# Two-layer graph network: masked cosine attention, then adjacency aggregation, both layer-normalised

A Trainium2 kernel in raw Bass, and a series of changes to it. Each change is traced through the code, then its result is given.

For each of 8 graphs the kernel computes masked attention over 8 row tiles, an ELU with residual and a layer norm, then multiplies by the adjacency matrix and a weight and normalises again. Each engine runs its own stream of steps: in step `j` it finishes graph `j - 1` (`old`), runs the attention of graph `j` (`own`) and prepares graph `j + 1` (`next`). Tensor passes transposes and small products through four PSUM banks in the order of `plan`; `ring_full` counts filled items and `bank_free` counts emptied banks. Scalar writes the high parts and vector or gpsimd the low parts of the operands of the three-term products, gpsimd does other elementwise work, and sync issues the DMAs. Semaphores with counts derived from `j` give the order across streams and, where needed, within one engine.

## The inputs

The reference program's inputs, by name, type and shape:

~~~text
x: float32 [8, 1024, 128]
adj: float32 [8, 1024, 1024]
L0_gnn_W_a: float32 [128, 128]
L0_gnn_bias: float32 [1, 128]
L1_gnn_weight: float32 [128, 128]
L1_gnn_bias: float32 [128]
~~~

## The kernel

This version passes the check below.

~~~python
from contextlib import ExitStack
import concourse.bass as bass
from concourse import mybir
F32 = mybir.dt.float32
F32R = mybir.dt.float32r
BF16 = mybir.dt.bfloat16
ALU = mybir.AluOpType
ACT = mybir.ActivationFunctionType
P = 128
SLOPE = -0.2
MASKED = -2.0 ** 126
TOP = 3.0e38
EPS = 1e-5
OLD, NEXT, OWN = "old", "next", "own"
class Step:
    def __init__(self, j, parity, old=True, next=True, own=True):
        self.j, self.parity, self.old, self.next, self.own = j, parity, old, next, own
class Ring:
    BANKS = 4
    def __init__(self, plan):
        self.plan = plan
        self.first = [item for part, item in plan if part == NEXT]
        self.old = sum(part == OLD for part, _ in plan)
    def place(self, step, item):
        if step is None:
            return self.first.index(item), 0
        has = {OWN: step.own, OLD: step.old, NEXT: step.next}
        index = [it for part, it in self.plan if has[part]].index(item)
        if not step.old:
            return len(self.first) + index, 0
        lacking = self.old if step.own else self.old + len(self.first)
        return len(self.first) - lacking + index, step.j
    def number(self, step, item):
        index, j = self.place(step, item)
        return j * len(self.plan) + index
    def bank(self, step, item):
        return self.place(step, item)[0] % self.BANKS
    def turn(self, step, item):
        index, j = self.place(step, item)
        return j * (len(self.plan) // self.BANKS) + index // self.BANKS
def gnn_kernel(nc, x, adj, w_a, bias0, weight, bias1, out):
    B, N, F = x.shape
    T = N // P
    HT = T // 2
    HN = N // 2
    QT = T // 4
    QN = N // 4
    CH = 2
    NCH = T // CH
    def halves(part, name, *which):
        return [(part, (name,) + which + (g,)) for g in range(2)]
    plan = (
        halves(OLD, "pT", T - 1) + [(OLD, ("h", 2))] + halves(OLD, "adjT", 0) + halves(NEXT, "xT")
        + [(OLD, ("h", 3))] + halves(OWN, "pT", 0) + halves(NEXT, "xp")
        + halves(OWN, "pT", 1) + halves(NEXT, "xpT")
        + halves(OWN, "pT", 2) + halves(NEXT, "y") + halves(OLD, "adjT", 1)
        + halves(OWN, "pT", 3) + [(OWN, ("h", 0))] + halves(OLD, "adjT", 2) + halves(OLD, "adjT", 3)
        + halves(OWN, "pT", 4) + halves(NEXT, "xsT") + halves(OLD, "adjT", 4) + halves(OLD, "adjT", 5)
        + [(OWN, ("h", 1))] + halves(OWN, "pT", 5) + [(OLD, ("w", 0))] + halves(OLD, "adjT", 6) + halves(OLD, "adjT", 7)
        + halves(OWN, "pT", 6) + [(OLD, ("w", 1))]
    )
    ring = Ring(plan)
    split = Ring([entry for entry in plan if entry[1][0] in ("pT", "adjT", "xsT")])
    with ExitStack() as ctx:
        def sb(name, shape, dt=F32):
            return ctx.enter_context(nc.sbuf_tensor(name, shape, dt))
        def psum(name, shape, dt=F32):
            return ctx.enter_context(nc.psum_tensor(name, shape, dt))
        def sem(name):
            return ctx.enter_context(nc.semaphore(name))
        adj_nat = sb("adj_nat", [P, 2, NCH, CH, N])
        adj_hi = sb("adj_hi", [P, 2, T, QN], F32R)
        adj_lo = sb("adj_lo", [P, 2, T, QN], F32R)
        p_hi = sb("p_hi", [P, 2, T, QN], F32R)
        p_lo = sb("p_lo", [P, 2, T, QN], F32R)
        score = sb("score", [P, 2, N])
        maskadd = sb("maskadd", [P, 2, N], BF16)
        x_nat = sb("x_nat", [P, 2, T, F])
        x_hi = sb("x_hi", [P, T, F], F32R)
        x_lo = sb("x_lo", [P, T, F], F32R)
        xp_t = sb("xp_t", [P, T, P])
        xp = sb("xp", [P, T, F])
        gram = sb("gram", [P, F])
        xs_hi = sb("xs_hi", [P, 2, N], F32R)
        xs_lo = sb("xs_lo", [P, 2, N], F32R)
        h_t = sb("h_t", [P, 2, QN])
        exp_h = sb("exp_h", [P, HT, F])
        u_t = sb("u_t", [P, HN])
        y = sb("y", [P, T, F])
        x1_hi = sb("x1_hi", [P, T, F], F32R)
        x1_lo = sb("x1_lo", [P, T, F], F32R)
        z = sb("z", [P, T, F])
        stats = sb("stats", [P, T, 6])
        mv = sb("mv", [P, T, 2])
        mv2 = sb("mv2", [P, T, 2])
        var_eps = sb("var_eps", [P, 2, T])
        neg_mean = sb("neg_mean", [P, HT])
        shift = sb("shift", [P, HT])
        rstd = sb("rstd", [P, T])
        rstd2 = sb("rstd2", [P, T])
        magsq = sb("magsq", [P, T])
        rmag = sb("rmag", [P, T])
        neg_max = sb("neg_max", [P, 2, T])
        neg_part = sb("neg_part", [P, 2])
        total = sb("total", [P, 2, T])
        rtotal = sb("rtotal", [P, T])
        neg_half = sb("neg_half", [P, T])
        ident = sb("ident", [P, P])
        wa_sb = sb("wa_sb", [F, F])
        w1_sb = sb("w1_sb", [F, F])
        b0_sb = sb("b0_sb", [P, F])
        b1_sb = sb("b1_sb", [P, F])
        s_ps = psum("s_ps", [P, 2, 512])
        banks = psum("banks", [P, Ring.BANKS, 512])
        h_bank = psum("h_bank", [P, 512])
        u_bank = psum("u_bank", [P, 512])
        h_ps = h_bank[:, 0:QN]
        u_ps = u_bank[:, 0:QN]
        gram_ps = u_bank[:, QN:QN + F]
        const_in = sem("const_in")
        adj_in = [sem(f"adj_in{c}") for c in range(NCH)]
        x_in = [sem(f"x_in{g}") for g in range(2)]
        out_done = [sem(f"out_done{g}") for g in range(2)]
        setup = sem("setup")
        ring_full, hi_ready = sem("ring_full"), sem("hi_ready")
        bank_free = [sem(f"bank_free{b}") for b in range(Ring.BANKS)]
        score_full = sem("score_full")
        relu_ready = sem("relu_ready")
        mask_ready = sem("mask_ready")
        lrelu_ready = sem("lrelu_ready")
        negv_half, negv_ready = sem("negv_half"), sem("negv_ready")
        p_ready = sem("p_ready")
        h_full, ht_ready = sem("h_full"), sem("ht_ready")
        gram_full, gram_ready = sem("gram_full"), sem("gram_ready")
        u_full, ut_ready = sem("u_full"), sem("ut_ready")
        xhi_ready, xlo_ready = sem("xhi_ready"), sem("xlo_ready")
        exph_ready = sem("exph_ready")
        high_added, x_used = sem("high_added"), sem("x_used")
        stat1_ready, rstd1_ready = sem("stat1_ready"), sem("rstd1_ready")
        x1_ready, x1hi_ready, x1lo_ready = sem("x1_ready"), sem("x1hi_ready"), sem("x1lo_ready")
        z_ready = sem("z_ready")
        stat2_ready, rstd2_ready = sem("stat2_ready"), sem("rstd2_ready")
        out_ready = [sem(f"out_ready{g}") for g in range(2)]
        rmag_ready, xs_ready, xs_split = sem("rmag_ready"), sem("xs_ready"), sem("xs_split")
        rtotal_ready, y_ready = sem("rtotal_ready"), sem("y_ready")
        half_stats1, half_stats2 = sem("half_stats1"), sem("half_stats2")
        eps1_ready, eps2_ready = sem("eps1_ready"), sem("eps2_ready")
        mean_negated, shift_ready = sem("mean_negated"), sem("shift_ready")
        def steps(eng, one_step):
            one_step(Step(0, 0, old=False))
            with eng.Fori(0, (B - 2) // 2) as k:
                for u in range(2):
                    one_step(Step(k * 2 + (1 + u), (1 + u) % 2))
            one_step(Step(B - 1, (B - 1) % 2, next=False))
            one_step(Step(B, B % 2, next=False, own=False))
        met = {"sp": sem("met_sp"), "pool": sem("met_pool"), "dve": sem("met_dve")}
        def hold(eng, name):
            eng.sem_inc(met[name], 1)
        def wait_full(eng, step, item):
            eng.wait_ge(ring_full, ring.number(step, item) + 1)
            return banks[:, ring.bank(step, item)]
        def wait_taken(eng, step, *items, into=None):
            last = {ring.bank(step, item): item for item in items}
            for bank, item in last.items():
                if into is None or bank != ring.bank(step, into):
                    eng.wait_ge(bank_free[bank], ring.turn(step, item) + 1)
        def freed(step, item):
            return bank_free[ring.bank(step, item)]
        def tiles_of(src, n):
            return src[:, 0:n * P].rearrange("p (t f) -> p t f", t=n)
        def p_place(part, i, g):
            return part[:, (i // QT) % 2, g * HT:(g + 1) * HT, (i % QT) * P:(i % QT + 1) * P]
        block = ctx.enter_context(nc.Block())
        @block.sync
        def _(sp):
            def load_adj(c, j, parity):
                sp.dma_start(adj_nat[:, parity, c], adj[j, c * CH * P:(c + 1) * CH * P, :]
                             .rearrange("(t p) m -> p t m", p=P)).then_inc(adj_in[c], 16)
            def load_x(g, j, parity):
                sp.dma_start(x_nat[:, parity, g * HT:(g + 1) * HT], x[j, g * HN:(g + 1) * HN, :]
                             .rearrange("(t p) f -> p t f", p=P)).then_inc(x_in[g], 16)
            load_x(0, 0, 0)
            load_x(1, 0, 0)
            sp.dma_start(wa_sb[:], w_a).then_inc(const_in, 16)
            sp.dma_start(w1_sb[:], weight).then_inc(const_in, 16)
            sp.dma_start(b0_sb[:], bias0.broadcast_to([P, F])).then_inc(const_in, 16)
            sp.dma_start(b1_sb[:], bias1.rearrange("(a f) -> a f", a=1).broadcast_to([P, F])).then_inc(const_in, 16)
            for c in range(NCH):
                load_adj(c, 0, 0)
            def one_step(st):
                def next_adj(c):
                    if not st.next:
                        return
                    if st.old:
                        sp.wait_ge(ring_full, ring.number(st, ("adjT", CH * c + CH - 1, 1)) + 1)
                        hold(sp, "sp")
                    sp.wait_ge(mask_ready, st.j * T + (CH * c + 1))
                    hold(sp, "sp")
                    load_adj(c, st.j + 1, 1 - st.parity)
                def store(half):
                    if not st.old:
                        return
                    sp.wait_ge(out_ready[half], st.j)
                    hold(sp, "sp")
                    sp.dma_start(out[st.j - 1, half * HN:(half + 1) * HN, :].rearrange("(t p) f -> p t f", p=P),
                                 z[:, half * HT:(half + 1) * HT]).then_inc(out_done[half], 16)
                for g in range(2):
                    if st.next:
                        if st.old:
                            sp.wait_ge(xlo_ready, st.j * 2)
                            hold(sp, "sp")
                        else:
                            sp.wait_ge(ring_full, ring.number(None, ("xT", g)) + 1)
                        load_x(g, st.j + 1, 1 - st.parity)
                for c in range(NCH - 1):
                    next_adj(c)
                store(0)
                next_adj(NCH - 1)
                store(1)
            steps(sp, one_step)
            for half in range(2):
                sp.wait_ge(out_done[half], 16 * (B + 1))
        @block.tensor
        def _(pe):
            def opened(step, item):
                turn = ring.turn(step, item)
                if step is not None and step.old or turn > 0:
                    pe.wait_ge(bank_free[ring.bank(step, item)], turn)
                return banks[:, ring.bank(step, item)]
            def transposes(dst, tiles):
                for t, tile in enumerate(tiles):
                    mm = pe.transpose(dst[:, t * P:(t + 1) * P], tile, ident[:])
                mm.then_inc(ring_full, 1)
            def prep_xT(step, j, parity, g):
                dst = opened(step, ("xT", g))
                pe.wait_ge(x_in[g], (j + 1) * 16)
                transposes(dst, [x_nat[:, parity, g * HT + t, :] for t in range(HT)])
            def prep_xp(step, g):
                dst = opened(step, ("xp", g))
                wait_taken(pe, step, ("xT", g), into=("xp", g))
                for t in range(HT):
                    mm = pe.matmul(dst[:, t * F:(t + 1) * F], xp_t[:, g * HT + t, :], wa_sb[:], start=True, stop=True)
                mm.then_inc(ring_full, 1)
            def prep_gram(step):
                wait_taken(pe, step, ("xp", 0), ("xp", 1))
                for t in range(T):
                    mm = pe.matmul(gram_ps, xp[:, t, :], xp[:, t, :], start=(t == 0), stop=(t == T - 1))
                mm.then_inc(gram_full, 1)
            def prep_xpT(step, g):
                dst = opened(step, ("xpT", g))
                wait_taken(pe, step, ("xp", g), into=("xpT", g))
                transposes(dst, [xp[:, g * HT + t, :] for t in range(HT)])
            def prep_y(step, j):
                pe.wait_ge(gram_ready, j + 1)
                for g in range(2):
                    dst = opened(step, ("y", g))
                    wait_taken(pe, step, ("xpT", g), into=("y", g))
                    for t in range(HT):
                        mm = pe.matmul(dst[:, t * F:(t + 1) * F], xp_t[:, g * HT + t, :], gram[:], start=True, stop=True)
                    mm.then_inc(ring_full, 1)
            def prep_xsT(step, j):
                pe.wait_ge(xs_ready, j + 1)
                for g in range(2):
                    transposes(opened(step, ("xsT", g)), [xp[:, g * HT + t, :] for t in range(HT)])
            def transpose_adj(st, i):
                if not st.old:
                    return
                for g in range(2):
                    transposes(opened(st, ("adjT", i, g)),
                               [adj_nat[:, 1 - st.parity, i // CH, i % CH, m * P:(m + 1) * P]
                                for m in range(g * HT, (g + 1) * HT)])
            def scores(st, i, j):
                if i == 0:
                    pe.wait_ge(xs_split, j + 1)
                rows = slice(i * P, (i + 1) * P)
                for hf in range(2):
                    cols = slice(hf * HN, (hf + 1) * HN)
                    if st.old or i > 0:
                        pe.wait_ge((negv_half, negv_ready)[hf], j * T + i)
                    hi, lo = xs_hi[:, st.parity], xs_lo[:, st.parity]
                    pe.matmul(s_ps[:, hf], hi[:, rows], hi[:, cols], start=True, stop=False)
                    pe.matmul(s_ps[:, hf], hi[:, rows], lo[:, cols], start=False, stop=False)
                    pe.matmul(s_ps[:, hf], lo[:, rows], hi[:, cols], start=False, stop=True).then_inc(score_full, 1)
            def transpose_p(st, i, j):
                pe.wait_ge(p_ready, j * T + i + 1)
                for g in range(2):
                    transposes(opened(st, ("pT", i, g)),
                               [score[:, i % 2, m * P:(m + 1) * P] for m in range(g * HT, (g + 1) * HT)])
            def split_product(dst, stationary, moving):
                (s_hi, s_lo), (m_hi, m_lo) = stationary, moving
                for m in range(T):
                    pe.matmul(dst, s_hi[:, m, :], m_hi[:, m, :], start=(m == 0), stop=False)
                    pe.matmul(dst, s_hi[:, m, :], m_lo[:, m, :], start=False, stop=False)
                    mm = pe.matmul(dst, s_lo[:, m, :], m_hi[:, m, :], start=False, stop=(m == T - 1))
                return mm
            def attend(st, q, j, any_before):
                wait_taken(pe, st, ("pT", q * QT + QT - 1, 0), ("pT", q * QT + QT - 1, 1))
                if any_before:
                    pe.wait_ge(ht_ready, j * 4 + q)
                if q == 0:
                    pe.wait_ge(xlo_ready, j * 2 + 2)
                split_product(h_ps, (x_hi, x_lo), (p_hi[:, q % 2], p_lo[:, q % 2])).then_inc(h_full, 1)
            def transpose_h(st, j, q):
                pe.wait_ge(ht_ready, j * 4 + q + 1)
                transposes(opened(st, ("h", q)), [h_t[:, q % 2, t * P:(t + 1) * P] for t in range(QT)])
            def aggregate(st, j, q):
                if q == 0:
                    pe.wait_ge(x1lo_ready, j * 2 + 2)
                wait_taken(pe, st, ("adjT", q * QT + QT - 1, 0), ("adjT", q * QT + QT - 1, 1))
                if q >= 1:
                    pe.wait_ge(ut_ready, j * 4 + q)
                split_product(u_ps, (x1_hi, x1_lo), (adj_hi[:, q % 2], adj_lo[:, q % 2])).then_inc(u_full, 1)
            def project(st, j, half):
                dst = opened(st, ("w", half))
                pe.wait_ge(ut_ready, j * 4 + 2 * half + 2)
                for t in range(HT):
                    mm = pe.matmul(dst[:, t * F:(t + 1) * F], u_t[:, t * P:(t + 1) * P], w1_sb[:], start=True, stop=True)
                mm.then_inc(ring_full, 1)
            pe.wait_ge(setup, 3)
            pe.wait_ge(const_in, 64)
            prep_xT(None, 0, 0, 0)
            prep_xT(None, 0, 0, 1)
            prep_xp(None, 0)
            prep_xp(None, 1)
            prep_xpT(None, 0)
            prep_xpT(None, 1)
            prep_gram(None)
            prep_y(None, 0)
            prep_xsT(None, 0)
            def one_step(st):
                j, old, own, next = st.j, st.old, st.own, st.next
                for i in range(T):
                    if own:
                        scores(st, i, j)
                    if i == 1 and old:
                        transpose_h(st, j - 1, 3)
                    if i == 6 and own:
                        transpose_h(st, j, 1)
                    if own and i > 0:
                        transpose_p(st, i - 1, j)
                    if i == 0:
                        if old:
                            transpose_p(st, T - 1, j - 1)
                            transpose_h(st, j - 1, 2)
                            transpose_adj(st, 0)
                            attend(st, 3, j - 1, True)
                        if next:
                            for g in range(2):
                                prep_xT(st, j + 1, 1 - st.parity, g)
                    if i == 1 and next:
                        for g in range(2):
                            prep_xp(st, g)
                    if i == 2 and next:
                        prep_gram(st)
                        for g in range(2):
                            prep_xpT(st, g)
                    if i == 3:
                        if next:
                            prep_y(st, j + 1)
                        transpose_adj(st, 1)
                        if own:
                            attend(st, 0, j, old)
                    if i == 4 and own:
                        transpose_h(st, j, 0)
                    if i == 6 and old:
                        project(st, j - 1, 0)
                    if 4 <= i < T - 1:
                        if not own:
                            for t in range(2 * i - 6, 2 * i - 4):
                                transpose_adj(st, t)
                        if old:
                            aggregate(st, j - 1, i - 4)
                        if i == 5:
                            if own:
                                attend(st, 1, j, True)
                            if next:
                                prep_xsT(st, j + 1)
                        if own:
                            for t in range(2 * i - 6, 2 * i - 4):
                                transpose_adj(st, t)
                    if i == 7:
                        if old:
                            aggregate(st, j - 1, 3)
                            project(st, j - 1, 1)
                        if own:
                            attend(st, 2, j, True)
            steps(pe, one_step)
        @block.scalar
        def _(act):
            def take(step, item, dst):
                src = wait_full(act, step, item)
                nc.scalar.copy(dst, tiles_of(src, HT)).then_inc(freed(step, item), 1)
            def take_hi(step, item, dst):
                src = wait_full(act, step, item)
                nc.scalar.copy(dst, src if item[0] == "xsT" else tiles_of(src, HT)).then_inc(hi_ready, 1)
            def take_p(st, i, j, any_before):
                q = i // QT
                if i % QT == 0 and (any_before or q >= 2):
                    act.wait_ge(h_full, j * 4 + (q - 1))
                for g in range(2):
                    take_hi(st, ("pT", i, g), p_place(p_hi, i, g))
            def take_adj(st, i):
                if not st.old:
                    return
                if i % QT == 0 and i >= HT:
                    act.wait_ge(u_full, (st.j - 1) * 4 + (i // QT - 1))
                for g in range(2):
                    take_hi(st, ("adjT", i, g), p_place(adj_hi, i, g))
            def take_h(j, q):
                act.wait_ge(h_full, j * 4 + (q + 1))
                nc.scalar.copy(h_t[:, q % 2], h_ps).then_inc(ht_ready, 1)
            def take_u(j, q):
                act.wait_ge(u_full, j * 4 + (q + 1))
                nc.scalar.copy(u_t[:, (q % 2) * QN:(q % 2 + 1) * QN], u_ps).then_inc(ut_ready, 1)
            def take_gram(j):
                act.wait_ge(gram_full, j + 1)
                nc.scalar.copy(gram[:], gram_ps).then_inc(gram_ready, 1)
            def prep_xT(step, g):
                take(step, ("xT", g), xp_t[:, g * HT:(g + 1) * HT, :])
            def prep_xp(step, g):
                take(step, ("xp", g), xp[:, g * HT:(g + 1) * HT, :])
            def prep_xpT(step, g):
                take(step, ("xpT", g), xp_t[:, g * HT:(g + 1) * HT, :])
            def prep_xsT(step, parity):
                for g in range(2):
                    take_hi(step, ("xsT", g), xs_hi[:, parity, g * HN:(g + 1) * HN])
            def high_x(j, g, parity, any_before):
                if any_before:
                    if g == 0:
                        act.wait_ge(h_full, j * 4)
                    act.wait_ge(x_used, (j - 1) * 2 + (g + 1))
                tiles = slice(g * HT, (g + 1) * HT)
                nc.scalar.copy(x_hi[:, tiles], x_nat[:, parity, tiles]).then_inc(xhi_ready, 1)
            def store_norm(j):
                act.wait_ge(shift_ready, j + 1)
                for r in range(HT):
                    last = nc.scalar.activation(z[:, r, :], z[:, r, :], ACT.Identity, scale=rstd2[:, r:r + 1],
                                                bias=shift[:, r:r + 1])
                last.then_inc(out_ready[0], 1)
            def high_x1(j, g):
                act.wait_ge(x1_ready, j * 2 + (g + 1))
                tiles = slice(g * HT, (g + 1) * HT)
                nc.scalar.copy(x1_hi[:, tiles], y[:, tiles]).then_inc(x1hi_ready, 1)
            def exp_of_h(st, g):
                wait_taken(act, st, ("h", 2 * g), ("h", 2 * g + 1))
                nc.scalar.activation(exp_h[:], y[:, g * HT:(g + 1) * HT], ACT.Exp).then_inc(exph_ready, 1)
            prep_xT(None, 0)
            prep_xT(None, 1)
            prep_xp(None, 0)
            prep_xp(None, 1)
            prep_xpT(None, 0)
            prep_xpT(None, 1)
            take_gram(0)
            prep_xsT(None, 0)
            def one_step(st):
                j, old, own, next = st.j, st.old, st.own, st.next
                def exponentials(i):
                    if own:
                        act.wait_ge(negv_ready, j * T + i + 1)
                        nc.scalar.activation(score[:, i % 2], score[:, i % 2], ACT.Exp, scale=-1.0,
                                             bias=neg_max[:, st.parity, i:i + 1],
                                             accum_out=total[:, st.parity, i:i + 1]).then_inc(p_ready, 1)
                for i in range(T):
                    if own:
                        for hf in range(2):
                            act.wait_ge(score_full, j * (2 * T) + (2 * i + hf + 1))
                            nc.scalar.activation(score[:, i % 2, hf * HN:(hf + 1) * HN], s_ps[:, hf], ACT.Relu,
                                                 scale=SLOPE - 1.0).then_inc(relu_ready, 1)
                    if i == 0:
                        if old:
                            take_p(st, T - 1, j - 1, True)
                            take_adj(st, 0)
                        exponentials(i)
                        if old:
                            take_h(j - 1, 3)
                        if next:
                            for g in range(2):
                                prep_xT(st, g)
                    if i == 1:
                        if own:
                            take_p(st, 0, j, old)
                        if old:
                            exp_of_h(st, 1)
                        if own:
                            high_x(j, 0, st.parity, old)
                        if next:
                            for g in range(2):
                                prep_xp(st, g)
                        exponentials(i)
                    if i == 2:
                        if own:
                            high_x(j, 1, st.parity, old)
                            take_p(st, 1, j, old)
                        if next:
                            take_gram(j + 1)
                            for g in range(2):
                                prep_xpT(st, g)
                        exponentials(i)
                    if i == 3:
                        if own:
                            take_p(st, 2, j, old)
                        if old:
                            high_x1(j - 1, 0)
                        take_adj(st, 1)
                        exponentials(i)
                        if own:
                            take_h(j, 0)
                        if old:
                            high_x1(j - 1, 1)
                    if i >= 4:
                        if own:
                            take_p(st, i - 1, j, old)
                        if i < T - 1:
                            exponentials(i)
                        if old and own:
                            take_u(j - 1, i - 4)
                        if i == T - 1:
                            exponentials(i)
                    if i == 5:
                        if own:
                            take_h(j, 1)
                        if next:
                            prep_xsT(st, 1 - st.parity)
                    if 4 <= i < T - 1:
                        take_adj(st, 2 * i - 6)
                        if i == 6 and own:
                            exp_of_h(st, 0)
                        take_adj(st, 2 * i - 5)
                    if i >= 4 and old and not own:
                        take_u(j - 1, i - 4)
                    if i == 7:
                        if old:
                            store_norm(j - 1)
                        if own:
                            take_h(j, 2)
            steps(act, one_step)
        @block.gpsimd
        def _(pool):
            nc.gpsimd.memset(neg_half[:], -0.5).then_inc(setup, 1)
            nc.gpsimd.memset(ident[:], 0.0).then_inc(setup, 1)
            pool.wait_ge(setup, 2)
            nc.gpsimd.affine_select(out=ident[:], in_=ident[:], compare_op=ALU.not_equal, fill=1.0, base=0,
                                    pattern=[[-1, P]], channel_multiplier=1).then_inc(setup, 1)
            pool.wait_ge(const_in, 64)
            def scale_xp(step, j):
                wait_taken(pool, step, ("y", 1))
                nc.gpsimd.tensor_tensor(rmag[:], magsq[:], neg_half[:], ALU.pow).then_inc(rmag_ready, 1)
                pool.wait_ge(rmag_ready, j + 1)
                nc.gpsimd.tensor_tensor(xp[:], xp[:], rmag[:].unsqueeze(2).broadcast_to([P, T, F]), ALU.mult
                                        ).then_inc(xs_ready, 1)
            def inverse_std(stat_count, sems, counts, layer, tiles):
                stat_ready, eps_ready, done = sems
                mean_var, inv = ((mv, rstd), (mv2, rstd2))[layer]
                pool.wait_ge(stat_ready, stat_count)
                hold(pool, "pool")
                nc.gpsimd.tensor_scalar(var_eps[:, layer, tiles], mean_var[:, tiles, 1], EPS, 1.0, ALU.add, ALU.mult
                                        ).then_inc(eps_ready, 1)
                pool.wait_ge(eps_ready, counts)
                nc.gpsimd.tensor_tensor(inv[:, tiles], var_eps[:, layer, tiles], neg_half[:, tiles], ALU.pow
                                        ).then_inc(done, 1)
            def inverse_std0(j):
                inverse_std(j * 2 + 2, (stat1_ready, eps1_ready, rstd1_ready), j + 1, 0, slice(0, T))
            def inverse_std1(j, g):
                inverse_std(j * 2 + (g + 1), (stat2_ready, eps2_ready, rstd2_ready), j * 2 + (g + 1), 1,
                            slice(g * HT, (g + 1) * HT))
            def shift_of_norm(j):
                nc.gpsimd.tensor_scalar(neg_mean[:], mv2[:, 0:HT, 0], -1.0, 0.0, ALU.mult, ALU.add
                                        ).then_inc(mean_negated, 1)
                pool.wait_ge(mean_negated, j + 1)
                pool.wait_ge(rstd2_ready, j * 2 + 1)
                nc.gpsimd.tensor_tensor(shift[:], neg_mean[:], rstd2[:, 0:HT], ALU.mult).then_inc(shift_ready, 1)
            def low_x(j, g, parity):
                pool.wait_ge(xhi_ready, j * 2 + (g + 1))
                tiles = slice(g * HT, (g + 1) * HT)
                nc.gpsimd.tensor_tensor(x_lo[:, tiles], x_nat[:, parity, tiles], x_hi[:, tiles].bitcast(F32),
                                        ALU.subtract).then_inc(xlo_ready, 1)
            def low_x1(j, g):
                pool.wait_ge(x1hi_ready, j * 2 + (g + 1))
                tiles = slice(g * HT, (g + 1) * HT)
                nc.gpsimd.tensor_tensor(x1_lo[:, tiles], y[:, tiles], x1_hi[:, tiles].bitcast(F32), ALU.subtract
                                        ).then_inc(x1lo_ready, 1)
            def start_z(j, g):
                pool.wait_ge(out_done[g], (j + 1) * 16)
                hold(pool, "pool")
                tiles = slice(g * HT, (g + 1) * HT)
                nc.gpsimd.tensor_tensor(z[:, tiles], y[:, tiles], b1_sb[:].unsqueeze(1).broadcast_to([P, HT, F]),
                                        ALU.add).then_inc(z_ready, 1)
            scale_xp(None, 0)
            def one_step(st):
                j = st.j
                for i in range(T):
                    if st.own:
                        pool.wait_ge(mask_ready, j * T + i + 1)
                        for hf in range(2):
                            pool.wait_ge(relu_ready, j * (2 * T) + (2 * i + hf + 1))
                            cols = slice(hf * HN, (hf + 1) * HN)
                            nc.gpsimd.tensor_tensor(score[:, i % 2, cols], score[:, i % 2, cols],
                                                    maskadd[:, i % 2, cols], ALU.add).then_inc(lrelu_ready, 1)
                    if i == 1 and st.own:
                        low_x(j, 0, st.parity)
                    if i == 2:
                        if st.own:
                            low_x(j, 1, st.parity)
                        if st.old:
                            inverse_std0(j - 1)
                    if i == 3 and st.old:
                        low_x1(j - 1, 0)
                        low_x1(j - 1, 1)
                    if i == 4:
                        if st.old:
                            start_z(j - 1, 0)
                        if st.next:
                            scale_xp(st, j + 1)
                    if i == 5 and st.old:
                        start_z(j - 1, 1)
                    if i == 7 and st.old:
                        inverse_std1(j - 1, 0)
                        shift_of_norm(j - 1)
                        inverse_std1(j - 1, 1)
            steps(pool, one_step)
        @block.vector
        def _(dve):
            def row_mask(j, parity, i):
                if i % CH == 0:
                    dve.wait_ge(adj_in[i // CH], (j + 1) * 16)
                nc.vector.tensor_scalar(maskadd[:, i % 2], adj_nat[:, parity, i // CH, i % CH], 0.0, MASKED,
                                        ALU.is_le, ALU.mult).then_inc(mask_ready, 1)
            def negate_and_max(st, i):
                low = (neg_part[:, i % 2:i % 2 + 1], neg_max[:, st.parity, i:i + 1])
                for hf in range(2):
                    cols = slice(hf * HN, (hf + 1) * HN)
                    dve.wait_ge(lrelu_ready, st.j * (2 * T) + (2 * i + hf + 1))
                    if hf == 1:
                        dve.wait_ge(negv_half, st.j * T + (i + 1))
                    hold(dve, "dve")
                    nc.vector.tensor_tensor_reduce(score[:, i % 2, cols], s_ps[:, hf], score[:, i % 2, cols],
                                                   -1.0, (TOP, low[0])[hf], ALU.add, ALU.min, low[hf]
                                                   ).then_inc((negv_half, negv_ready)[hf], 1)
            def take_lo(step, item, hi, lo):
                dve.wait_ge(hi_ready, split.number(step, item) + 1)
                src = banks[:, ring.bank(step, item)]
                if item[0] != "xsT":
                    src = tiles_of(src, HT)
                nc.vector.tensor_tensor(lo, src, hi.bitcast(F32), ALU.subtract).then_inc(freed(step, item), 1)
            def take_p(st, i):
                for g in range(2):
                    take_lo(st, ("pT", i, g), p_place(p_hi, i, g), p_place(p_lo, i, g))
            def take_adj(st, i):
                if st.old:
                    for g in range(2):
                        take_lo(st, ("adjT", i, g), p_place(adj_hi, i, g), p_place(adj_lo, i, g))
            def norm_squares(step):
                for g in range(2):
                    if g == 1:
                        wait_taken(dve, step, ("y", 0))
                        hold(dve, "dve")
                    src = wait_full(dve, step, ("y", g))
                    for t in range(HT):
                        r = g * HT + t
                        last = nc.vector.tensor_tensor_reduce(exp_h[:, t, :], src[:, t * F:(t + 1) * F], xp[:, r, :],
                                                              1.0, 0.0, ALU.mult, ALU.add, magsq[:, r:r + 1])
                    last.then_inc(freed(step, ("y", g)), 1)
            def split_xsT(step, parity):
                for g in range(2):
                    cols = slice(g * HN, (g + 1) * HN)
                    take_lo(step, ("xsT", g), xs_hi[:, parity, cols], xs_lo[:, parity, cols])
                wait_taken(dve, step, ("xsT", 1))
                dve.sem_inc(xs_split, 1)
            def statistics(src, mean_var, g, j, raw, done):
                tiles = range(g * HT, (g + 1) * HT)
                for r in tiles:
                    last = nc.vector.bn_stats(stats[:, r, :], src[:, r, :])
                last.then_inc(raw, 1)
                dve.wait_ge(raw, j * 2 + (g + 1))
                hold(dve, "dve")
                for r in tiles:
                    last = nc.vector.bn_aggr(mean_var[:, r, :], stats[:, r, :])
                last.then_inc(done, 1)
            def finish_attention(st, j, q, parity):
                dve.wait_ge(p_ready, j * T + (q + 1) * QT)
                tiles = slice(q * QT, (q + 1) * QT)
                nc.vector.reciprocal(rtotal[:, tiles], total[:, parity, tiles]).then_inc(rtotal_ready, 1)
                src = wait_full(dve, st, ("h", q))
                if q == 0 and st.old:
                    dve.wait_ge(z_ready, (j - 1) * 2 + 1)
                dve.wait_ge(rtotal_ready, j * 4 + (q + 1))
                for t in range(QT):
                    r = q * QT + t
                    last = nc.vector.scalar_tensor_tensor(y[:, r, :], src[:, t * F:(t + 1) * F], rtotal[:, r:r + 1],
                                                          b0_sb[:], ALU.mult, ALU.add)
                last.then_inc(freed(st, ("h", q)), 1)
            def add_residual0(j, g):
                tiles = slice(g * HT, (g + 1) * HT)
                dve.wait_ge(exph_ready, j * 2 + (g + 1))
                nc.vector.scalar_tensor_tensor(y[:, tiles], y[:, tiles], 0.0, x_hi[:, tiles].bitcast(F32), ALU.max,
                                               ALU.add).then_inc(high_added, 1)
                dve.wait_ge(high_added, j * 2 + (g + 1))
                nc.vector.tensor_tensor(y[:, tiles], y[:, tiles], x_lo[:, tiles].bitcast(F32), ALU.add
                                        ).then_inc(x_used, 1)
                dve.wait_ge(x_used, j * 2 + (g + 1))
                nc.vector.scalar_tensor_tensor(y[:, tiles], exp_h[:], 1.0, y[:, tiles], ALU.min, ALU.add
                                               ).then_inc(y_ready, 1)
            def statistics0(j, g):
                dve.wait_ge(y_ready, j * 2 + (g + 1))
                statistics(y, mv, g, j, half_stats1, stat1_ready)
            def layer_norm0(j, g):
                dve.wait_ge(rstd1_ready, j + 1)
                for r in range(g * HT, (g + 1) * HT):
                    last = nc.vector.tensor_scalar(y[:, r, :], y[:, r, :], mv[:, r, 0:1], rstd[:, r:r + 1],
                                                   ALU.subtract, ALU.mult)
                last.then_inc(x1_ready, 1)
            def finish_layer1(st, j, half):
                src = wait_full(dve, st, ("w", half))
                dve.wait_ge(z_ready, j * 2 + (half + 1))
                zh = z[:, half * HT:(half + 1) * HT, :]
                nc.vector.tensor_tensor(zh, tiles_of(src, HT), zh, ALU.add).then_inc(freed(st, ("w", half)), 1)
            def statistics1(st, j, half):
                wait_taken(dve, st, ("w", half))
                statistics(z, mv2, half, j, half_stats2, stat2_ready)
            def store_norm(j):
                dve.wait_ge(rstd2_ready, j * 2 + 2)
                for r in range(HT, T):
                    last = nc.vector.tensor_scalar(z[:, r, :], z[:, r, :], mv2[:, r, 0:1], rstd2[:, r:r + 1],
                                                   ALU.subtract, ALU.mult)
                last.then_inc(out_ready[1], 1)
            for half in range(2):
                nc.vector.memset(z[:, half * HT, 0:1], 0.0).then_inc(out_done[half], 16)
            dve.wait_ge(const_in, 64)
            norm_squares(None)
            row_mask(0, 0, 0)
            split_xsT(None, 0)
            def one_step(st):
                j, old, own, next = st.j, st.old, st.own, st.next
                for i in range(T):
                    if i == 0:
                        if old:
                            take_p(st, T - 1)
                        if own:
                            negate_and_max(st, i)
                            row_mask(j, st.parity, i + 1)
                        if old:
                            finish_attention(st, j - 1, 2, 1 - st.parity)
                            take_adj(st, 0)
                            add_residual0(j - 1, 0)
                    if i == 1:
                        if old:
                            finish_attention(st, j - 1, 3, 1 - st.parity)
                        if own:
                            take_p(st, 0)
                            negate_and_max(st, i)
                            row_mask(j, st.parity, i + 1)
                        if old:
                            add_residual0(j - 1, 1)
                    if i == 2:
                        if own:
                            take_p(st, 1)
                            negate_and_max(st, i)
                        if old:
                            statistics0(j - 1, 0)
                            statistics0(j - 1, 1)
                        if own:
                            row_mask(j, st.parity, i + 1)
                    if i == 3:
                        if own:
                            take_p(st, 2)
                        if next:
                            norm_squares(st)
                        if old:
                            layer_norm0(j - 1, 0)
                        if own:
                            negate_and_max(st, i)
                        if old:
                            layer_norm0(j - 1, 1)
                        if own:
                            row_mask(j, st.parity, i + 1)
                        take_adj(st, 1)
                    if i == 4:
                        if own:
                            row_mask(j, st.parity, i + 1)
                            take_p(st, 3)
                            finish_attention(st, j, 0, st.parity)
                            negate_and_max(st, i)
                        take_adj(st, 2)
                        take_adj(st, 3)
                    if i == 5:
                        if own:
                            row_mask(j, st.parity, i + 1)
                            take_p(st, 4)
                            negate_and_max(st, i)
                        if next:
                            split_xsT(st, 1 - st.parity)
                        take_adj(st, 4)
                        take_adj(st, 5)
                    if i == 6:
                        if own:
                            row_mask(j, st.parity, i + 1)
                            finish_attention(st, j, 1, st.parity)
                            take_p(st, 5)
                            negate_and_max(st, i)
                        if old:
                            finish_layer1(st, j - 1, 0)
                        take_adj(st, 6)
                        take_adj(st, 7)
                        if old:
                            statistics1(st, j - 1, 0)
                    if i == 7:
                        if own:
                            take_p(st, 6)
                            negate_and_max(st, i)
                        if old:
                            finish_layer1(st, j - 1, 1)
                            statistics1(st, j - 1, 1)
                        if next:
                            row_mask(j + 1, 1 - st.parity, 0)
                        if old:
                            store_norm(j - 1)
            steps(dve, one_step)
_INS = ["x", "adj", "L0_gnn_W_a", "L0_gnn_bias", "L1_gnn_weight", "L1_gnn_bias"]
_OUTS = [((8, 1024, 128), "float32")]
def kernel(**inputs):
    import numpy as _np
    import concourse.bacc as _bacc
    from concourse import mybir as _mybir
    from concourse.bass_utils import run_bass_kernel_spmd as _run
    nc = _bacc.Bacc("TRN2", target_bir_lowering=False, num_devices=1)
    arrays, args = {}, []
    for name in _INS:
        a = _np.ascontiguousarray(inputs[name])
        arrays[f"in_{name}_dram"] = a
        args.append(nc.dram_tensor(f"in_{name}_dram", a.shape, _mybir.dt.from_np(a.dtype), kind="ExternalInput").ap())
    for i, (shape, dtype) in enumerate(_OUTS):
        dt = _mybir.dt.from_np(_np.dtype(dtype))
        args.append(nc.dram_tensor(f"out_{i}_dram", shape, dt, kind="ExternalOutput").ap())
    gnn_kernel(nc, *args)
    r = _run(nc, [arrays], core_ids=[0])
    return r.results[0]["out_0_dram"]
~~~

## The check

Each version is built for the chip and then run in the instruction-level simulator with its race detector on. The run must end, and the outputs must be finite and agree with the reference within bounds. A version can fail by a data race (a PSUM bank conflict among them), a semaphore race, a deadlock, NaN or inf, wrong values, a read of memory that it has not written, or a refusal by the build. The simulator fills memory that was never written with NaN and refuses most reads of bytes that still belong to an earlier tile.

## Change 1, to the kernel above

~~~diff
--- before.py
+++ after.py
@@ -574,11 +574,6 @@
                 tiles = slice(g * HT, (g + 1) * HT)
                 nc.gpsimd.tensor_tensor(x_lo[:, tiles], x_nat[:, parity, tiles], x_hi[:, tiles].bitcast(F32),
                                         ALU.subtract).then_inc(xlo_ready, 1)
-            def low_x1(j, g):
-                pool.wait_ge(x1hi_ready, j * 2 + (g + 1))
-                tiles = slice(g * HT, (g + 1) * HT)
-                nc.gpsimd.tensor_tensor(x1_lo[:, tiles], y[:, tiles], x1_hi[:, tiles].bitcast(F32), ALU.subtract
-                                        ).then_inc(x1lo_ready, 1)
             def start_z(j, g):
                 pool.wait_ge(out_done[g], (j + 1) * 16)
                 hold(pool, "pool")
@@ -603,9 +598,6 @@
                             low_x(j, 1, st.parity)
                         if st.old:
                             inverse_std0(j - 1)
-                    if i == 3 and st.old:
-                        low_x1(j - 1, 0)
-                        low_x1(j - 1, 1)
                     if i == 4:
                         if st.old:
                             start_z(j - 1, 0)
@@ -709,6 +701,11 @@
                     last = nc.vector.tensor_scalar(y[:, r, :], y[:, r, :], mv[:, r, 0:1], rstd[:, r:r + 1],
                                                    ALU.subtract, ALU.mult)
                 last.then_inc(x1_ready, 1)
+            def low_x1(j, g):
+                dve.wait_ge(x1hi_ready, j * 2 + (g + 1))
+                tiles = slice(g * HT, (g + 1) * HT)
+                nc.vector.tensor_tensor(x1_lo[:, tiles], y[:, tiles], x1_hi[:, tiles].bitcast(F32), ALU.subtract
+                                        ).then_inc(x1lo_ready, 1)
             def finish_layer1(st, j, half):
                 src = wait_full(dve, st, ("w", half))
                 dve.wait_ge(z_ready, j * 2 + (half + 1))
@@ -774,6 +771,9 @@
                         if own:
                             row_mask(j, st.parity, i + 1)
                         take_adj(st, 1)
+                        if old:
+                            low_x1(j - 1, 0)
+                            low_x1(j - 1, 1)
                     if i == 4:
                         if own:
                             row_mask(j, st.parity, i + 1)
~~~

The change moves `low_x1` from the gpsimd stream to the vector stream, where both halves run after `take_adj(st, 1)` at `i == 3`. Two things are to be checked: whether `start_z` on gpsimd reads `y` only after `layer_norm0` has written it in every step, the one with `own=False` included, and whether the vector stream's wait on `x1hi_ready` can always be met by `high_x1`.

At `i == 4` gpsimd calls `start_z(j - 1, 0)`, whose only wait is `pool.wait_ge(out_done[g], (j + 1) * 16)`; `hold` merely increments a semaphore. In a step with `own`, gpsimd has also waited for `mask_ready` at `j * T + 5`, raised by a `row_mask` that vector issues behind both `layer_norm0` calls. In the last step, `st.j` 8 with `own=False`, that wait is skipped. `out_done[0]` must reach 128: 16 from the `memset` and 7 × 16 from the stores of graphs 0 to 6, so it says nothing about graph 7.

Ahead of it gpsimd has run `inverse_std0(7)`, whose `rstd1_ready` count of 8 releases `layer_norm0(7, 0)`. Gpsimd's read of `y[:, 0:4]` and vector's write of it follow the same event, and no line orders one against the other.

As for `x1hi_ready`, `high_x1` waits on `x1_ready`, which vector raises ahead of `low_x1`, and the vector work that scalar's `take_h(j, 0)` needs is issued earlier, so that wait can be met. The race is on `y`, and `z` can take rows that are not normalised.

Verdict: it fails with a data race.

Result: the version failed with a data race.

~~~text
RaceCondition: Single-core race (core 0)
WRITE(y) without proper synchronization with prior op READ(y) which is Pool instruction #241, but this WRITE is only synchronized with Pool instructions through #240.
Prior Instruction I-4063 :  PL TensorTensor out=[dt.float32@z_set:[[1024, 128], [1, 512]]] in=[dt.float32@y_set:[[1024, 128], [1, 512]], dt.float32@b1_sb_set:[[128, 128], [0, 4], [1, 128]]] op=AluOpType.add  update:S[z_ready]++1
[cut]
~~~

## Change 2, to the kernel above

~~~diff
--- before.py
+++ after.py
@@ -298,7 +298,7 @@
                 if any_before:
                     pe.wait_ge(ht_ready, j * 4 + q)
                 if q == 0:
-                    pe.wait_ge(xlo_ready, j * 2 + 2)
+                    pe.wait_ge(xlo_ready, j + 1)
                 split_product(h_ps, (x_hi, x_lo), (p_hi[:, q % 2], p_lo[:, q % 2])).then_inc(h_full, 1)
             def transpose_h(st, j, q):
                 pe.wait_ge(ht_ready, j * 4 + q + 1)
@@ -334,6 +334,8 @@
                         scores(st, i, j)
                     if i == 1 and old:
                         transpose_h(st, j - 1, 3)
+                    if i == 4 and own:
+                        transpose_h(st, j, 0)
                     if i == 6 and own:
                         transpose_h(st, j, 1)
                     if own and i > 0:
~~~

The change makes `attend` wait for `xlo_ready` at `j + 1` when `q == 0`, and adds a call of `transpose_h(st, j, 0)` at `i == 4` ahead of `transpose_p`. Two things are to be checked: whether tensor issues each `plan` item once and in order, so that `ring_full` matches `ring.number`, and whether both halves of `x_lo` are written before `split_product` reads them.

`plan` holds `halves(OWN, "pT", 3)` and then a single `(OWN, ("h", 0))`. In step 0 these have numbers 24, 25 and 26. Tensor now issues `transpose_h(st, j, 0)` ahead of `transpose_p(st, i - 1, j)` and again behind it. The extra transposes raise `ring_full` from 24 to 25, the count at which scalar reads `("pT", 3, 0)`, before that item is in its bank. This breaks the ring, but only at `i == 4`; `attend(st, 0, j, old)` runs at `i == 3`.

`low_x` raises `xlo_ready` once per half: to 1 for `g` 0 and to 2 for `g` 1 in step 0. The wait there is now `j + 1`, which is 1, so the first half alone satisfies it. `split_product` then reads `x_lo[:, m, :]` for `m` 0 to 7, and tiles 4 to 7 come from `low_x(0, 1)` at gpsimd's `i == 2`.

Of tensor's other waits, `negv_half` and `negv_ready` at 3 and `p_ready` at 3 reach furthest into gpsimd's stream, and they lead back to its additions into `score` for `i == 2`, which are issued in front of `low_x(0, 1)`. Nothing orders the second half's write before the read, so `x_lo` is raced.

Verdict: it fails with a data race.

Result: the version failed with a data race.

~~~text
RaceCondition: Single-core race (core 0)
READ(x_lo) without proper synchronization with prior op WRITE(x_lo) which is Pool instruction #18, but this READ is only synchronized with Pool instructions through #17.
Prior Instruction I-3676 :  PL TensorTensor wait:S[xhi_ready]>=2 out=[dt.float32r@x_lo_set+512:[[1024, 128], [1, 512]]] in=[dt.float32@x_nat_set+512:[[2048, 128], [1, 512]], dt.float32@x_hi_set+512:[[1024, 128], [1, 512]]] op=AluOpType.subtract  update:S[xlo_ready]++1
Current Instruction I-483 :  PE Matmult out=[dt.float32@h_bank_set:[[512, 128], [1, 256]]] in=[dt.float32r@p_hi_set+1024:[[4096, 128], [1, 256]], dt.float32r@x_lo_set+512:[[1024, 128], [1, 128]]] start_tensor_calc=False stop_tensor_calc=False tile_size=(128, 128) tile_position=(0, 0) 
~~~

## Change 3, to the kernel above

~~~diff
--- before.py
+++ after.py
@@ -574,14 +574,10 @@
                 tiles = slice(g * HT, (g + 1) * HT)
                 nc.gpsimd.tensor_tensor(x_lo[:, tiles], x_nat[:, parity, tiles], x_hi[:, tiles].bitcast(F32),
                                         ALU.subtract).then_inc(xlo_ready, 1)
-            def low_x1(j, g):
-                pool.wait_ge(x1hi_ready, j * 2 + (g + 1))
-                tiles = slice(g * HT, (g + 1) * HT)
-                nc.gpsimd.tensor_tensor(x1_lo[:, tiles], y[:, tiles], x1_hi[:, tiles].bitcast(F32), ALU.subtract
-                                        ).then_inc(x1lo_ready, 1)
             def start_z(j, g):
                 pool.wait_ge(out_done[g], (j + 1) * 16)
                 hold(pool, "pool")
+                pool.wait_ge(x1_ready, j * 2 + (g + 1))
                 tiles = slice(g * HT, (g + 1) * HT)
                 nc.gpsimd.tensor_tensor(z[:, tiles], y[:, tiles], b1_sb[:].unsqueeze(1).broadcast_to([P, HT, F]),
                                         ALU.add).then_inc(z_ready, 1)
@@ -603,9 +599,6 @@
                             low_x(j, 1, st.parity)
                         if st.old:
                             inverse_std0(j - 1)
-                    if i == 3 and st.old:
-                        low_x1(j - 1, 0)
-                        low_x1(j - 1, 1)
                     if i == 4:
                         if st.old:
                             start_z(j - 1, 0)
@@ -709,6 +702,11 @@
                     last = nc.vector.tensor_scalar(y[:, r, :], y[:, r, :], mv[:, r, 0:1], rstd[:, r:r + 1],
                                                    ALU.subtract, ALU.mult)
                 last.then_inc(x1_ready, 1)
+            def low_x1(j, g):
+                dve.wait_ge(x1hi_ready, j * 2 + (g + 1))
+                tiles = slice(g * HT, (g + 1) * HT)
+                nc.vector.tensor_tensor(x1_lo[:, tiles], y[:, tiles], x1_hi[:, tiles].bitcast(F32), ALU.subtract
+                                        ).then_inc(x1lo_ready, 1)
             def finish_layer1(st, j, half):
                 src = wait_full(dve, st, ("w", half))
                 dve.wait_ge(z_ready, j * 2 + (half + 1))
@@ -774,6 +772,11 @@
                         if own:
                             row_mask(j, st.parity, i + 1)
                         take_adj(st, 1)
+                        if next:
+                            norm_squares(st)
+                        if old:
+                            low_x1(j - 1, 0)
+                            low_x1(j - 1, 1)
                     if i == 4:
                         if own:
                             row_mask(j, st.parity, i + 1)
~~~

The change moves `low_x1` from gpsimd to vector, adds an `x1_ready` wait to `start_z`, and adds a `norm_squares(st)` call after `take_adj(st, 1)`. Two things are to be checked: whether each `("y", g)` item is read while its bank holds it and raises `bank_free` once per step, and whether `start_z` reads `y` only after `layer_norm0` has written it.

In step 0 `("y", 0)` is number 22: bank 2, turn 5. `norm_squares` writes its products to `exp_h[:, t, :]` for both halves; between them stands `wait_taken(dve, step, ("y", 0))`, a wait for `bank_free[2]` at 6. The call already at `i == 3` raises that count from 5 to 6, so its own second half waits for its first.

In the added call the count is 6 before it starts, and `ring_full` at 24 has also been met. Its `g == 1` reductions therefore start with no wait on its `g == 0` reductions, and both write `exp_h[:, 0, :]`. The Trainium skill's VectorE page says the drain between Vector instructions is no visibility fence. These products are scratch, so that overlap alone breaks only the check's rule. The surplus `bank_free` increments do real harm: in step 1 `("xT", 1)`, turn 10 of bank 2, may overwrite `("h", 2)`, turn 9, before `finish_attention` reads it. Tensor issues that one step later.

`start_z` waits for `x1_ready` at `j * 2 + (g + 1)`, raised by the last write of `layer_norm0(j, g)`, so `y` is ordered. The race is on `exp_h`.

Verdict: it fails with a data race.

Result: the version failed with a data race.

~~~text
RaceCondition: Single-core race (core 0)
WRITE(exp_h) without proper synchronization with prior op WRITE(exp_h) which is DVE instruction #64, but this WRITE is only synchronized with DVE instructions through #60.
Prior Instruction I-4173 : DVE TENSOR_TENSOR_REDUCE wait:S[ring_full]>=23 out=[dt.float32@exp_h_set:[[512, 128], [1, 128]], dt.float32@magsq_set:[[8, 128], [1, 1]]] in=[dt.float32@banks_set+1024:[[2048, 128], [1, 128]], dt.float32@xp_set:[[1024, 128], [1, 128]], 0, 1] isa_opcode=174 verify=True op_name=TENSOR_TENSOR_REDUCE rd1_en=True subdim=0 shape=CustomDveShape.TTSS imm2=0.0 row=1 perf_max=0 stateful=False 
[cut]
~~~

## Change 4, to the kernel above

~~~diff
--- before.py
+++ after.py
@@ -207,7 +207,7 @@
                 for g in range(2):
                     if st.next:
                         if st.old:
-                            sp.wait_ge(xlo_ready, st.j * 2)
+                            sp.wait_ge(xlo_ready, st.j)
                             hold(sp, "sp")
                         else:
                             sp.wait_ge(ring_full, ring.number(None, ("xT", g)) + 1)
~~~

The change lowers the `xlo_ready` count for which sync waits before `load_x` in steps with `old`, from `st.j * 2` to `st.j`. Two things are to be checked: whether both `low_x` reads of the `x_nat` half-buffers being overwritten are ordered before the loads in every step, and whether that order holds at `st.j` equal to 1, where no earlier `store` has waited on `out_ready`.

In step `j`, `load_x(g, st.j + 1, 1 - st.parity)` overwrites the rows of graph `j - 1`, which `low_x(j - 1, g)` read one step earlier. Both reads bring `xlo_ready` to `2j`, and the wait now asks for `j`. But sync has already passed `next_adj(3)` of step `j - 1`, with `mask_ready` at `8(j - 1) + 7`. That count comes from `row_mask` for row tile 6 at vector's `i == 5`, behind `negate_and_max(st, 4)`, which waited for `lrelu_ready` at `16(j - 1) + 10`. Gpsimd's additions for `i == 4` stand behind `low_x` at `i == 1` and `i == 2`, and by the Trainium skill's GPSIMD page each core finishes its share of one instruction before the next. Both reads precede the loads.

At `st.j` 1 the step before has `old=False`, so `store` returns at once and `next_adj` skips its `ring_full` wait. It has `next`, so `mask_ready` at 7 remains. This needs the tenth gpsimd addition; `low_x(0, 0)` and `low_x(0, 1)` stand after the fourth and sixth. Scalar's `high_x` reads precede these through `xhi_ready`. The order holds, and a smaller count cannot block sync.

Verdict: it passes the check.

Result: the version passed the check.

## Change 5, to the kernel above

~~~diff
--- before.py
+++ after.py
@@ -574,14 +574,10 @@
                 tiles = slice(g * HT, (g + 1) * HT)
                 nc.gpsimd.tensor_tensor(x_lo[:, tiles], x_nat[:, parity, tiles], x_hi[:, tiles].bitcast(F32),
                                         ALU.subtract).then_inc(xlo_ready, 1)
-            def low_x1(j, g):
-                pool.wait_ge(x1hi_ready, j * 2 + (g + 1))
-                tiles = slice(g * HT, (g + 1) * HT)
-                nc.gpsimd.tensor_tensor(x1_lo[:, tiles], y[:, tiles], x1_hi[:, tiles].bitcast(F32), ALU.subtract
-                                        ).then_inc(x1lo_ready, 1)
             def start_z(j, g):
                 pool.wait_ge(out_done[g], (j + 1) * 16)
                 hold(pool, "pool")
+                pool.wait_ge(x1_ready, j * 2 + (g + 1))
                 tiles = slice(g * HT, (g + 1) * HT)
                 nc.gpsimd.tensor_tensor(z[:, tiles], y[:, tiles], b1_sb[:].unsqueeze(1).broadcast_to([P, HT, F]),
                                         ALU.add).then_inc(z_ready, 1)
@@ -603,9 +599,6 @@
                             low_x(j, 1, st.parity)
                         if st.old:
                             inverse_std0(j - 1)
-                    if i == 3 and st.old:
-                        low_x1(j - 1, 0)
-                        low_x1(j - 1, 1)
                     if i == 4:
                         if st.old:
                             start_z(j - 1, 0)
@@ -709,6 +702,11 @@
                     last = nc.vector.tensor_scalar(y[:, r, :], y[:, r, :], mv[:, r, 0:1], rstd[:, r:r + 1],
                                                    ALU.subtract, ALU.mult)
                 last.then_inc(x1_ready, 1)
+            def low_x1(j, g):
+                dve.wait_ge(x1hi_ready, j * 2 + (g + 1))
+                tiles = slice(g * HT, (g + 1) * HT)
+                nc.vector.tensor_tensor(x1_lo[:, tiles], y[:, tiles], x1_hi[:, tiles].bitcast(F32), ALU.subtract
+                                        ).then_inc(x1lo_ready, 1)
             def finish_layer1(st, j, half):
                 src = wait_full(dve, st, ("w", half))
                 dve.wait_ge(z_ready, j * 2 + (half + 1))
@@ -774,6 +772,9 @@
                         if own:
                             row_mask(j, st.parity, i + 1)
                         take_adj(st, 1)
+                        if old:
+                            low_x1(j - 1, 0)
+                            low_x1(j - 1, 1)
                     if i == 4:
                         if own:
                             row_mask(j, st.parity, i + 1)
~~~

The change moves `low_x1` from gpsimd to vector, after `take_adj(st, 1)` at `i == 3`, and makes `start_z` wait on `x1_ready`. Two things are to be checked: whether vector's wait on `x1hi_ready` is free of a cycle through `take_h(j, 0)` and `high_x1` on scalar, and whether every read of `y` by `high_x1`, `low_x1` and `start_z` falls between `layer_norm0` and the next `finish_attention`.

`low_x1(j - 1, 1)` needs `x1hi_ready` at `2j`. Scalar reaches it in `high_x1(j - 1, 1)`, behind `exponentials(3)` and `take_h(j, 0)`. The exponentials need `negate_and_max(st, 3)` and `high_x1` needs `layer_norm0`, all earlier on vector at `i == 3`. `take_h(j, 0)` needs `attend(st, 0, j, old)`, which needs `xlo_ready` from gpsimd's `i == 2`, the banks of `("pT", 1, g)`, freed at vector's `i == 2`, and, through `transpose_adj(st, 1)` in a full step, those of `("pT", 2, g)`, freed at the top of `i == 3`. None of these waits on work behind `low_x1`, so there is no cycle.

`high_x1` and `start_z` wait on `x1_ready`, and `low_x1` on `high_x1`, so all read `y` after `layer_norm0`. Vector has waited for both `high_x1` copies before `finish_attention(st, j, 0, st.parity)`. That call waits for `z_ready` at `2j - 1` and for `rtotal_ready`, raised by a `reciprocal` behind `low_x1` in a queue that the Trainium skill's PSUM page calls strict FIFO. Tiles 4 to 7 are rewritten one step later, behind `finish_layer1(st, j - 1, 1)`, which waits for `z_ready` at `2j`. Every read lies in its window.

Verdict: it passes the check.

Result: the version passed the check.
